# A change to a kernel

A Trainium2 kernel in raw Bass. Each change is traced through the code before it is run; then its result is given, and at the end why.

## The inputs

From the reference program:

~~~python
kernel_name = 'mk_sandwich_d1_jaxref_r4_c8e2fa'
_drawn_inputs = setup_inputs
def setup_inputs(seed: int=0):
    np.random.seed(seed)
    _w = jnp.asarray
    def _L0_attn_setup():
        import jax, jax.numpy as jnp
        import numpy as np
        B, N, D = (2, 512, 256)
        H = 16
        HD = D // H
        ROPE_BASE = 10000.0
        def _rotate_half(t):
            t = t.reshape(*t.shape[:-1], -1, 2)
            x1, x2 = (t[..., 0], t[..., 1])
            return jnp.stack((-x2, x1), axis=-1).reshape(*t.shape[:-2], -1)
        def _apply_rope(t, cos, sin):
            return t * cos + _rotate_half(t) * sin
        key = jax.random.key(seed)
        ks = jax.random.split(key, 5)
        s = 0.02
        return {'x': jax.random.normal(ks[0], (B, N, D), dtype=jnp.float32), 'qkv_w': jax.random.normal(ks[1], (3 * D, D), dtype=jnp.float32) * s, 'qkv_b': jax.random.normal(ks[2], (3 * D,), dtype=jnp.float32) * s, 'proj_w': jax.random.normal(ks[3], (D, D), dtype=jnp.float32) * s, 'proj_b': jax.random.normal(ks[4], (D,), dtype=jnp.float32) * s}
    _L0_attn_in = _L0_attn_setup()
    def _L0_ffn_setup():
        import jax, jax.numpy as jnp
        import numpy as np
        D_MODEL, D_FF, RANK = (256, 1024, 64)
        B, S = (4, 1024)
        key = jax.random.key(seed)
        ks = jax.random.split(key, 7)
        return {'x': jax.random.normal(ks[0], (B, S, D_MODEL), dtype=jnp.float32), 'U1': jax.random.normal(ks[1], (D_MODEL, RANK), dtype=jnp.float32) * 0.02, 'V1': jax.random.normal(ks[2], (RANK, D_FF), dtype=jnp.float32) * 0.02, 'b1': jnp.zeros((D_FF,), dtype=jnp.float32), 'U2': jax.random.normal(ks[3], (D_FF, RANK), dtype=jnp.float32) * 0.02, 'V2': jax.random.normal(ks[4], (RANK, D_MODEL), dtype=jnp.float32) * 0.02, 'b2': jnp.zeros((D_MODEL,), dtype=jnp.float32)}
    _L0_ffn_in = _L0_ffn_setup()
    _d = {'L0_attn_x': _L0_attn_in['x'], 'L0_attn_qkv_w': _L0_attn_in['qkv_w'], 'L0_attn_qkv_b': _L0_attn_in['qkv_b'], 'L0_attn_proj_w': _L0_attn_in['proj_w'], 'L0_attn_proj_b': _L0_attn_in['proj_b'], 'L0_ffn_U1': _L0_ffn_in['U1'], 'L0_ffn_V1': _L0_ffn_in['V1'], 'L0_ffn_b1': _L0_ffn_in['b1'], 'L0_ffn_U2': _L0_ffn_in['U2'], 'L0_ffn_V2': _L0_ffn_in['V2'], 'L0_ffn_b2': _L0_ffn_in['b2']}
    _x0 = _d['L0_attn_x']
    _d['L0_attn_x'] = jax.random.normal(jax.random.fold_in(jax.random.key(seed), 1), (8, 1024, 256), dtype=_x0.dtype)
    del _x0
    return _d
def setup_inputs(seed=0):
    import zlib
    import numpy as np
    out = dict(_drawn_inputs(seed))
    spreads = {'L0_ffn_b1': (0.0, 0.1), 'L0_ffn_b2': (0.0, 0.1)}
    factors = {'L0_ffn_U1': 3.368, 'L0_ffn_V1': 3.797}
    for name, (base, spread) in spreads.items():
        noise = np.random.default_rng([zlib.crc32(name.encode()), seed]).standard_normal(out[name].shape)
        drawn = base * np.exp(spread * noise) if base else spread * noise
        out[name] = jnp.asarray(drawn.astype(out[name].dtype))
    for name, factor in factors.items():
        out[name] = (out[name] * factor).astype(out[name].dtype)
    return out
~~~

## The kernel

This version passes the check below. Parts that the changes do not touch are left out, as marked.

~~~python
import numpy as np
import concourse.bass as bass
from concourse import mybir
from contextlib import ExitStack
class Sig:
    def __init__(self, handle):
        self.h, self.n = handle, 0
    def now(self):
        return self, self.n
class Line:
    def __init__(self):
        self.steps, self.seen = [], {}
    def wait(self, *events):
        for e in events:
            if e is None:
                continue
            sig, value = e
            if value > self.seen.get(id(sig), 0):
                self.seen[id(sig)] = value
                self.steps.append((None, sig, value))
    def do(self, fn, sig=None, inc=1):
        self.steps.append((fn, sig, inc))
        if sig is None:
            return None
        sig.n += inc
        return sig, sig.n
    def run(self, eng):
        for fn, sig, value in self.steps:
            if fn is None:
                eng.wait_ge(sig.h, value)
            else:
                ins = fn(eng)
                if sig is not None:
                    ins.then_inc(sig.h, value)
def block_kernel(nc, x, w_qkv, b_qk, b_v, w_proj, b_proj, u1, v1, b1, u2, v2, b2,
                 tab_cos, tab_sin, tri, eye, out):
    fp32, bf16, fp32r = mybir.dt.float32, mybir.dt.bfloat16, mybir.dt.float32r
    ALU, ACT, AX = mybir.AluOpType, mybir.ActivationFunctionType, mybir.AxisListType
    NB, NT, D, FF, RK = 8, 1024, 256, 1024, 64
    NG = 4 * NB
    TERMS_Q, TERMS_K = (0, 0, 0, 1, 1, 2), (0, 1, 2, 0, 1, 0)
    EPS = 1e-5
    SLOTS = 12
    LAG = 3
    LEAD = 15
    LOAD = 21
    WIDTHS = [(0, 0), (0, 1), (0, 2), (0, 3)] + [(1, j) for j in range(8)]
    MAXES = [(3, 0), (2, 0), (1, 0), (0, 0), (4, 0), (5, 0), (6, 0), (7, 0), (7, 1), (6, 1), (5, 1), (4, 1)]
    split = nc.dram_tensor("split_parts", (2, 3, 2, 16, 16, NT), bf16, kind="Internal").ap()
    mid = nc.dram_tensor("block_mid", (NB * NT, D), fp32, kind="Internal").ap()
    x_rows = x.rearrange("b (t p) d -> b p t d", p=128)
    mid_rows = mid.rearrange("(c t p) d -> c p t d", p=128, t=4)
    out_rows = out.rearrange("b (c t p) d -> (b c) p t d", p=128, t=4)
    with ExitStack() as ctx:
        def sem(name):
            return Sig(ctx.enter_context(nc.semaphore(name)))
        with ExitStack() as mem:
            def sb(name, shape, dt=fp32):
                return mem.enter_context(nc.sbuf_tensor(name, shape, dt))
            X = [sb(f"X{i}", [128, 8, D]) for i in range(3)]
            XH = sb("XH", [128, 4, D])
            XT = sb("XT", [128, 2, NT])
            EO = sb("EO", [128, 4, 512])
            TA = sb("TA", [128, 2, 512])
            TB = sb("TB", [128, 2, 512])
            PARTS = sb("PARTS", [128, 3, 4, 512], bf16)
            QK = [sb(f"QK{i}", [99, 2, 4, NT], bf16) for i in range(3)]
            V = [sb(f"V{i}", [128, 8, 16, 17]) for i in range(2)]
            PB = [sb(f"PB{i}", [128, 4, 512]) for i in range(4)]
            OT = [sb(f"OT{i}", [128, 512]) for i in range(2)]
            AT = sb("AT", [128, 8, D])
            ATT = sb("ATT", [128, 2, 512])
            Y = sb("Y", [128, 4, D])
            WQ = sb("WQ", [128, 2, 768])
            WP = sb("WP", [128, 2, D])
            BQ = sb("BQ", [128, 4])
            BQS = sb("BQS", [128, 4])
            BV = sb("BV", [128, 2])
            BVW = sb("BVW", [128, 2, 128])
            BP = sb("BP", [128, D])
            COS = sb("COS", [128, NT])
            SIN = sb("SIN", [128, NT])
            TRI = sb("TRI", [128, 512])
            IDF = sb("IDF", [128, 128])
            IDB = sb("IDB", [128, 128], bf16)
            HALF = sb("HALF", [128, 4])
            ST = sb("ST", [128, 4, 6])
            MV = sb("MV", [128, 4, 2])
            VE = sb("VE", [128, 4])
            RS = sb("RS", [128, 4])
            NM = sb("NM", [128, 4])
            ST2 = sb("ST2", [128, 4, 6])
            MV2 = sb("MV2", [128, 4, 2])
            VE2 = sb("VE2", [128, 4])
            RS2 = sb("RS2", [128, 4])
            NM2 = sb("NM2", [128, 4])
            RC = sb("RC", [128, 4, 4])
            M = [sb(f"M{i}", [128, 4, 8]) for i in range(2)]
            MB = [sb(f"MB{i}", [128, 4, 4]) for i in range(2)]
            NR = sb("NR", [128, 32])
            NS = [sb(f"NS{i}", [128, 96], bf16) for i in range(2)]
            NSROW = [sb(f"NSROW{i}", [96, 128], bf16) for i in range(2)]
            MX = [mem.enter_context(nc.psum_tensor(f"MX{i}", [128, 512], fp32)) for i in range(3)]
            SS = [mem.enter_context(nc.psum_tensor(f"SS{i}", [128, 512], fp32)) for i in range(3)]
            PV = mem.enter_context(nc.psum_tensor("PV", [128, 512], fp32))
            MI = mem.enter_context(nc.psum_tensor("MI", [128, 512], fp32))
            pe, dve, act, pool, sp = (Line() for _ in range(5))
            s_wt = sem("s_weights")
            s_x = [sem(f"s_x{i}") for i in range(3)]
# ... lines 110 to 128 left out
            s_pv = sem("s_pv")
            s_ot = sem("s_out_copy")
            s_y = sem("s_y")
            s_yn = sem("s_ynorm")
            s_pw2 = sem("s_pow2")
            s_res = sem("s_residual")
            s_mid = sem("s_mid")
            def dma(dst, src, sig):
                return sp.do(lambda e: e.dma_start(dst, src), sig, 16)
            dma(X[0][:, :, :], x_rows[0], s_x[0])
            for dst, src in ((IDF[:, :], eye), (WQ[:, :, :], w_qkv.rearrange("(k p) n -> p k n", p=128)),
                             (BQ[:, :], b_qk), (COS[:, :], tab_cos), (SIN[:, :], tab_sin),
                             (BV[:, :], b_v), (TRI[:, :], tri),
                             (WP[:, :, :], w_proj.rearrange("(k p) n -> p k n", p=128)),
                             (BP[:, :], b_proj.partition_broadcast(128))):
                ev_w = dma(dst, src, s_wt)
            dma(X[1][:, :, :], x_rows[1], s_x[1])
            dve.do(lambda e: e.memset(HALF[:, :], -0.5), s_cst)
            for q in QK:
# ... lines 148 to 165 left out
            ev = {"misc": None, "mx": [None] * 3, "pb": [None] * 4, "pair": 0}
            def normed(free, stat, mv, ve, rs, nm, s_pw, src, sig):
                for j in range(4):
                    e1 = dve.do(lambda e, j=j: e.bn_stats(stat[:, j, :], src(j)), sig)
                dve.wait(e1)
                for j in range(4):
                    e1 = dve.do(lambda e, j=j: e.bn_aggr(mv[:, j, :], stat[:, j, :]), sig)
                dve.wait(e1)
                e2 = dve.do(lambda e: e.tensor_scalar(ve[:, :], mv[:, :, 1], EPS, None, ALU.add), sig)
                dve.wait(free)
                pool.wait(e2, free)
                return pool.do(lambda e: e.tensor_tensor(rs[:, :], ve[:, :], HALF[:, :], ALU.pow), s_pw)
# ... lines 178 to 181 left out
            def prep(b):
                xb = X[b % 3]
                cell = {}
                def ln(c):
                    def start():
                        dve.wait(cell["x"])
                        cell["pow"] = normed(ev.get("xh"), ST, MV, VE, RS, NM, s_pow, lambda j: xb[:, 4 * c + j, :], s_ln)
                    def rest():
                        dve.wait(cell["pow"])
                        e1 = dve.do(lambda e: e.scalar_tensor_tensor(
                            out=NM[:, :], in0=MV[:, :, 0], scalar=-1.0, in1=RS[:, :],
                            op0=ALU.mult, op1=ALU.mult), s_ln)
                        act.wait(e1, cell.get("xh_free"))
                        for j in range(4):
                            ev["xh"] = cell["xh"] = act.do(lambda e, j=j: e.activation(
                                XH[:, j, :], xb[:, 4 * c + j, :], ACT.Identity,
                                scale=RS[:, j:j + 1], bias=NM[:, j:j + 1]), s_xh)
                    return (start, None), (rest, None)
                def xt(c, k):
                    def start():
                        pe.wait(cell["xh"], ev["misc"])
                        for j in range(4):
                            fn = (lambda e, j=j: e.transpose(MI[:, 128 * j:128 * j + 128],
                                                             XH[:, j, 128 * k:128 * k + 128], IDF[:, :]))
                            cell["xh_free"] = pe.do(fn, s_mi if j == 3 else None)
                    def finish():
                        act.wait(cell["xh_free"], v_done.get(b - 1))
                        ev["misc"] = cell["xt", c] = act.do(lambda e: e.activation(
                            XT[:, k, 512 * c:512 * c + 512], MI[:, :], ACT.Copy), s_mia)
                    return start, finish
                def qk(c, m):
                    def start():
                        pe.wait(cell["xt", c], ev["misc"])
                        for k in range(2):
                            fn = (lambda e, k=k: e.matmul(
                                MI[:, :], WQ[:, k, 128 * m:128 * m + 128], XT[:, k, 512 * c:512 * c + 512],
                                start=(k == 0), stop=(k == 1)))
                            cell["qk"] = pe.do(fn, s_mi if k == 1 else None)
                    def finish():
                        act.wait(cell["qk"], ev.get(("eo", m // 2)))
                        ev["misc"] = cell["eo", m] = act.do(lambda e: e.activation(
                            EO[:, m, :], MI[:, :], ACT.Identity, bias=BQS[:, m:m + 1],
                            scale=0.25 if m < 2 else 1.0), s_mia)
                    return start, finish
                def bc(tab, c):
                    return tab[:, 512 * c:512 * c + 512].unsqueeze(1).to_broadcast([128, 2, 512])
                def rope(c, p, n):
                    pair = EO[:, 2 * p:2 * p + 2, :]
                    def start():
                        if n == 0:
                            pool.wait(cell["eo", 2 * p], cell["eo", 2 * p + 1], ev.get("rope"))
                            cell["r"] = pool.do(lambda e: e.tensor_tensor(TA[:, :, :], pair, bc(COS, c), ALU.mult), s_rope)
                        elif n == 1:
                            cell["r"] = pool.do(lambda e: e.tensor_tensor(TB[:, :, :], pair, bc(SIN, c), ALU.mult), s_rope)
                        elif n == 2:
                            pool.wait(cell["r"])
                            pool.do(lambda e: e.tensor_tensor(EO[:, 2 * p, :], TA[:, 0, :], TB[:, 1, :], ALU.subtract), s_rope)
                            ev["rope"] = cell["rr", p] = pool.do(lambda e: e.tensor_tensor(
                                EO[:, 2 * p + 1, :], TA[:, 1, :], TB[:, 0, :], ALU.add), s_rope)
                    return start, None
                def parts(c, p, n):
                    pair = EO[:, 2 * p:2 * p + 2, :]
                    def part(s):
                        return PARTS[:, s, 2 * p:2 * p + 2, :]
                    def start():
                        if n == 0:
                            dve.wait(cell["rr", p], ev.get(("parts", p)))
                            cell["c", p] = dve.do(lambda e: e.tensor_copy(part(0), pair), s_cast)
                        elif n == 1:
                            pool.wait(cell["c", p])
                            cell["c", p] = pool.do(lambda e: e.tensor_tensor(pair, pair, part(0), ALU.subtract), s_rope)
                        elif n == 2:
                            dve.wait(cell["c", p])
                            cell["c", p] = dve.do(lambda e: e.tensor_copy(part(1), pair), s_cast)
                        elif n == 3:
                            pool.wait(cell["c", p])
                            ev["eo", p] = cell["c", p] = pool.do(
                                lambda e: e.tensor_tensor(part(2), pair, part(1), ALU.subtract), s_rope)
                        else:
                            sp.wait(cell["c", p], load_done.get(4 * (b - 2) + 3), ev.get(("parts", p)))
                            for s in range(3):
                                for a in range(2):
                                    dst = split[b % 2, s, p, :, 8 * a:8 * a + 8, 512 * c:512 * c + 512]
                                    ev["parts", p] = part_done[b, p, c] = dma(
                                        dst.rearrange("h f t -> h f t"), PARTS[:, s, 2 * p + a, :], s_out[p])
                    return start, None
                def values(j0):
                    def start():
                        pe.wait(cell["xt", 0], cell["xt", 1], ev["misc"])
                        for j in (j0, j0 + 1):
                            for k in range(2):
                                fn = (lambda e, j=j, k=k: e.matmul(
                                    MI[:, 256 * (j - j0):256 * (j - j0) + 256], XT[:, k, 128 * j:128 * j + 128],
                                    WQ[:, k, 512:768], start=(k == 0), stop=(k == 1)))
                                cell["v"] = pe.do(fn, s_mi if (j, k) == (j0 + 1, 1) else None)
                        if j0 == 6:
                            v_done[b] = cell["v"]
                    def finish():
                        act.wait(cell["v"], ev.get(("pv", b - 2)))
                        ev["misc"] = ev["v", b] = act.do(lambda e: e.activation(
                            V[b % 2][:, j0:j0 + 2, :, 0:16],
                            MI[:, :].rearrange("p (j h d) -> p j h d", j=2, h=16), ACT.Copy), s_mia)
                    return start, finish
                def load():
                    if b >= 2:
                        sp.wait(ev.get(("res", b - 3)))
                        dma(xb[:, :, :], x_rows[b], s_x[b % 3])
                    cell["x"] = s_x[b % 3].now()
                idle = (lambda: None, None)
                l0, l1 = ln(0), ln(1)
                units = [l0[0], idle, idle, l0[1], idle, idle, xt(0, 0), xt(0, 1), l1[0]]
                for c in range(2):
                    units += [qk(c, 0), qk(c, 1), rope(c, 0, 0), qk(c, 2), rope(c, 0, 1), qk(c, 3), rope(c, 0, 2)]
                    units += ([l1[1]] if c == 0 else []) + [rope(c, 1, n) for n in range(3)]
                    for n in range(5):
                        if n == 0 and c == 0:
                            units += [parts(c, 0, n), xt(1, 0), parts(c, 1, n), xt(1, 1)]
                        else:
                            units += [parts(c, 0, n), parts(c, 1, n)]
                return (load, None), units, [values(j) for j in (0, 2, 4, 6)]
            def load_group(g):
                b, slot = g // 4, g % 3
                h0 = 4 * (g % 4)
                sp.wait(*(part_done[b, p, c] for p in range(2) for c in range(2)), ev.get(("qk", g - 3)))
                r = QK[slot]
                def rows(which, row, s0, n, same):
                    src = split[b % 2, s0, which, h0:h0 + 4, :, :].rearrange("h f t -> f h t")
                    for i in range(n):
                        if not same:
                            src = split[b % 2, s0 + i, which, h0:h0 + 4, :, :].rearrange("h f t -> f h t")
                        dma(r[row + 16 * i:row + 16 * i + 16, which, :, :], src, s_ld[slot])
                for t in range(6):
                    rows(0, 16 * t, TERMS_Q[t], 1, True)
                    rows(1, 16 * t, TERMS_K[t], 1, True)
                load_done[g] = s_ld[slot].now()
            max_ev = {}
            shift_done = {}
            def max_piece(g, s, h):
                t, part = MAXES[s]
                r = QK[g % 3]
                i = (48 * g + 4 * s + h) % 3
                k0 = 512 * part if t >= 4 else 0
                n = 512 if (t >= 4 and part == 0) else 128 * (t % 4 + 1)
                diag = t < 4 or part == 1
                pe.wait(load_done[g], ev["mx"][i])
                e1 = pe.do(lambda e: e.matmul(MX[i][:, 0:n], r[0:96, 0, h, 128 * t:128 * t + 128],
                                              r[0:96, 1, h, k0:k0 + n], start=True, stop=True), s_mx)
                dve.wait(e1, ev.get(("chain", g - 2)))
                acc = MB[g % 2][:, h, t - 4:t - 3] if part else M[g % 2][:, h, t:t + 1]
                if diag:
                    ev["mx"][i] = max_ev[g] = dve.do(lambda e: e.tensor_tensor_reduce(
                        MX[i][:, 0:n], MX[i][:, 0:n], TRI[:, 512 - n:512], 1.0, -3.0e38, ALU.add, ALU.max, acc), s_mv)
                else:
                    ev["mx"][i] = max_ev[g] = dve.do(lambda e: e.tensor_reduce(acc, MX[i][:, 0:n], AX.X, ALU.max), s_mv)
            def chain(g):
                m, mb, ns, row = M[g % 2], MB[g % 2], NS[g % 2], NSROW[g % 2]
                cell = {}
                flat = m[:, :, :].rearrange("p h t -> p (h t)")
                def start():
                    dve.wait(max_ev[g], ev.get(("ns", g - 2)))
                    e1 = dve.do(lambda e: e.tensor_tensor(m[:, :, 4:8], m[:, :, 4:8], mb[:, :, :], ALU.max), s_mc)
                    dve.wait(e1)
                    e1 = dve.do(lambda e: e.tensor_scalar(ns[:, 0:32], flat, -1.0, None, ALU.mult), s_mc)
                    dve.wait(e1)
                    e1 = ev["chain", g] = dve.do(lambda e: e.scalar_tensor_tensor(
                        out=NR[:, :], in0=flat, scalar=-1.0, in1=ns[:, 0:32], op0=ALU.mult, op1=ALU.subtract), s_mc)
                    dve.wait(e1)
                    e1 = dve.do(lambda e: e.tensor_copy(ns[:, 32:64], NR[:, :]), s_mc)
                    dve.wait(e1)
                    cell["ns"] = dve.do(lambda e: e.tensor_tensor(ns[:, 64:96], NR[:, :], ns[:, 32:64], ALU.subtract), s_mc)
                def turn():
                    pe.wait(cell["ns"], ev["misc"])
                    cell["t"] = ev["ns", g] = pe.do(lambda e: e.transpose(
                        MI[0:96, 0:64].bitcast(bf16), ns[:, :], IDB[:, :]), s_mi)
                def finish():
                    act.wait(cell["t"], shift_done.get(g - 2))
                    ev["misc"] = e1 = act.do(lambda e: e.activation(row[:, :], MI[0:96, 0:64].bitcast(bf16), ACT.Copy), s_mia)
                    sp.wait(e1, ev.get(("qk", g - 3)))
                    for s in range(3):
                        shift_done[g] = dma(QK[g % 3][96 + s:97 + s, 0, :, :].rearrange("a h (t p) -> a (h t) p", p=128),
                                            row[32 * s:32 * s + 32, :], s_sh[g % 3])
                return (start, None), (turn, finish)
            st_count = [0]
            def score(g, s, h):
# ... lines 366 to 375 left out
                if s == SLOTS - 1:
                    ev["qk", g] = e1
                act.wait(e1, ev["pb"][(SLOTS * g + s) % 4])
                ev["ss", i] = e2 = act.do(lambda e: e.activation(
                    buf[:, h, 0:w], SS[i][:, 0:w], ACT.Exp), s_ex)
                ev["p", g, s] = e2
                if h == 3 and j >= 4 * c:
                    pool.wait(e2)
                    ev["p", g, s] = pool.do(lambda e: e.affine_select(
                        buf[:, :, 0:128], buf[:, :, 0:128], pattern=[[0, 4], [1, 128]], base=0,
                        channel_multiplier=-1, compare_op=ALU.is_ge, fill=0.0), s_sel)
            ot_count = [0]
            def product(g, s):
                c, j = WIDTHS[s]
                off = max(0, 128 * (j - 4 * c))
                w = 512 - off
                k = (SLOTS * g + s) % 4
                buf, b = PB[k], g // 4
                pe.wait(ev["p", g, s], ev["v", b], ev.get("pvbank"), s_pv0.now())
                for h in range(4):
                    e1 = pe.do(lambda e, h=h: e.matmul(
                        PV[32 * h:32 * h + 17, off:512], V[b % 2][:, j, 4 * (g % 4) + h, :], buf[:, h, 0:w],
                        start=(j == 0), stop=(j == 4 * c + 3)), s_pv if h == 3 else None)
                ev["pb"][k] = e1
                if s == SLOTS - 1 and g % 4 == 3:
                    ev["pv", b] = e1
                if j == 4 * c + 3:
                    o = OT[ot_count[0] % 2]
                    n = ot_count[0]
                    ot_count[0] += 1
                    act.wait(e1, ev.get(("ot", n - 2)))
                    e2 = ev["pvbank"] = act.do(lambda e: e.activation(o[:, :], PV[:, :], ACT.Copy), s_ot)
                    def start():
                        pe.wait(e2, ev["misc"])
                        for q in range(4):
                            ev["ot", n] = pe.do(lambda e, q=q: e.transpose(
                                MI[:, 128 * q:128 * q + 128], o[:, 128 * q:128 * q + 128], IDF[:, :]),
                                s_mi if q == 3 else None)
                    def finish():
                        v4 = MI[:, :].rearrange("p (q h d) -> p q h d", q=4, h=4)
                        dve.wait(ev["ot", n], ev.get(("att", c)))
                        e3 = dve.do(lambda e: e.reciprocal(RC[:, :, :].unsqueeze(3), v4[:, :, :, 16:17]), s_y)
                        dve.wait(e3)
                        h0 = 64 * (g % 4)
                        ev["misc"] = ev["at", b, c] = dve.do(lambda e: e.tensor_tensor(
                            AT[:, 4 * c:4 * c + 4, h0:h0 + 64].rearrange("p q (h d) -> p q h d", h=4),
                            v4[:, :, :, 0:16], RC[:, :, :].unsqueeze(3).to_broadcast([128, 4, 4, 16]), ALU.mult), s_y)
                    return start, finish
                return None
            def post(b, c):
                cell = {}
                def turn(k):
                    def start():
                        pe.wait(ev["at", b, c], ev["misc"])
                        for q in range(4):
                            cell["t"] = pe.do(lambda e, q=q: e.transpose(
                                MI[:, 128 * q:128 * q + 128], AT[:, 4 * c + q, 128 * k:128 * k + 128], IDF[:, :]),
                                s_mi if q == 3 else None)
                        ev["att", c] = cell["t"]
                    def finish():
                        act.wait(cell["t"], ev.get("attfree"))
                        ev["misc"] = cell["att"] = act.do(lambda e: e.activation(ATT[:, k, :], MI[:, :], ACT.Copy), s_mia)
                    return start, finish
                def proj(q0):
                    def start():
                        pe.wait(cell["att"], ev["misc"])
                        for q in (q0, q0 + 1):
                            for k in range(2):
                                cell["p"] = pe.do(lambda e, q=q, k=k: e.matmul(
                                    MI[:, 256 * (q - q0):256 * (q - q0) + 256], ATT[:, k, 128 * q:128 * q + 128],
                                    WP[:, k, :], start=(k == 0), stop=(k == 1)),
                                    s_mi if (q, k) == (q0 + 1, 1) else None)
                        ev["attfree"] = cell["p"]
                    def finish():
                        dve.wait(cell["p"], ev.get("yfree"))
                        for q in (q0, q0 + 1):
                            ev["misc"] = cell["y"] = dve.do(lambda e, q=q: e.tensor_tensor(
                                Y[:, q, :], MI[:, 256 * (q - q0):256 * (q - q0) + 256], BP[:, :], ALU.add), s_y)
                    return start, finish
                def norm():
                    def start():
                        dve.wait(cell["y"])
                        cell["pow"] = normed(ev.get("yn"), ST2, MV2, VE2, RS2, NM2, s_pw2, lambda j: Y[:, j, :], s_y)
                    def rest():
                        dve.wait(cell["pow"])
                        e1 = dve.do(lambda e: e.scalar_tensor_tensor(
                            out=NM2[:, :], in0=MV2[:, :, 0], scalar=-1.0, in1=RS2[:, :],
                            op0=ALU.mult, op1=ALU.mult), s_y)
                        act.wait(e1)
                        for j in range(4):
                            ev["yn"] = cell["y"] = act.do(lambda e, j=j: e.activation(
                                Y[:, j, :], Y[:, j, :], ACT.Identity,
                                scale=RS2[:, j:j + 1], bias=NM2[:, j:j + 1]), s_yn)
                    return (start, None), (rest, None)
                def residual(j0):
                    def start():
                        pool.wait(cell["y"])
                        ev["res", b] = pool.do(lambda e: e.tensor_tensor(
                            Y[:, j0:j0 + 2, :], Y[:, j0:j0 + 2, :], X[b % 3][:, 4 * c + j0:4 * c + j0 + 2, :], ALU.add), s_res)
                        if j0 == 2:
                            sp.wait(ev["res", b], ev.get("yfree"))
                            ev["yfree"] = dma(mid_rows[2 * b + c], Y[:, :, :], s_mid)
                    return start, None
                idle = (lambda: None, None)
                n0, n1 = norm()
                return [turn(0), turn(1), idle, proj(0), proj(2), n0, idle, n1, idle, residual(0), residual(2)]
            jobs = {}
            def plan(t, unit):
                jobs.setdefault(t, []).append(unit)
            def spread(units, t0, t1):
                for n, u in enumerate(units):
                    plan(t0 + (t1 - t0) * n // len(units), u)
            per = 4 * SLOTS
            early = {}
            first = []
            for b in range(NB):
                load, qk_units, v_units = prep(b)
                if b < 2:
                    first.append(load)
                else:
                    early[per * (b - 1) - 24] = load[0]
                if b == 0:
                    first += qk_units + v_units
                else:
                    spread(qk_units, per * (b - 1) - 20, per * (b - 1) + 23)
                    spread(v_units, per * (b - 1) + 24, per * (b - 1) + 44)
                spread(post(b, 0), per * b + 3 * SLOTS + 4 + LAG + 1, per * b + per + 2)
                spread(post(b, 1), per * b + per + LAG + 1, per * b + per + LAG + 1 + 12)
            pending = []
            def finish():
                while pending:
                    f = pending.pop()
                    if f:
                        f()
            def run(unit):
                finish()
                unit[0]()
                pending.append(unit[1])
            for u in first:
                run(u)
            finish()
            loads = {SLOTS * g - LOAD: g for g in range(NG)}
            queue = []
            last = SLOTS * NG + LAG + 1 + 16
            for t in range(-LEAD, last):
                for due in sorted(k for k in jobs if k <= t):
                    queue += jobs.pop(due)
                if t == -LEAD:
                    for tt in sorted(k for k in loads if k < -LEAD):
                        load_group(loads.pop(tt))
                if t in early:
                    early[t]()
                if t in loads:
                    load_group(loads.pop(t))
                g, s = divmod(t, SLOTS)
                gm, sm = divmod(t + LEAD, SLOTS)
                gp, sp_ = divmod(t - LAG, SLOTS)
                busy, maxing, multiplying = 0 <= g < NG, 0 <= gm < NG, 0 <= gp < NG
                def filler():
                    if queue:
                        run(queue.pop(0))
                after = None
                for h in range(4):
                    if busy:
                        score(g, s, h)
                    if h in (1, 3):
                        finish()
                    if maxing:
                        max_piece(gm, sm, h)
                    if h in (0, 2) or (queue and queue[0][1] is None):
                        filler()
                    if h == 1 and multiplying:
                        after = product(gp, sp_)
                if after:
                    queue.insert(0, after)
                if maxing and sm == SLOTS - 1:
                    a, bb = chain(gm)
                    a[0]()
                    queue.insert(1, bb)
            while queue:
                run(queue.pop(0))
            finish()
            sp.wait(s_mid.now())
            with nc.Block() as block:
                block.sync(sp.run)
                block.tensor(pe.run)
                block.vector(dve.run)
                block.scalar(act.run)
                block.gpsimd(pool.run)
        with ExitStack() as mem:
            def sb(name, shape, dt=fp32):
                return mem.enter_context(nc.sbuf_tensor(name, shape, dt))
            NP = NB
            X1 = [sb(f"F_X{i}", [128, 2, 4, D]) for i in range(5)]
            FXH = [sb(f"F_XH{i}", [128, 4, D]) for i in range(4)]
            FXT = sb("F_XT", [128, 2, 512])
            FP = [sb(f"F_P{i}", [128, 512], fp32r) for i in range(4)]
            H = [sb(f"F_H{i}", [128, 2, 8, 512]) for i in range(2)]
            FQ = [sb(f"F_Q{i}", [128, 512]) for i in range(2)]
            FY = [sb(f"F_Y{i}", [128, 2, 4, D]) for i in range(2)]
# ... lines 576 to 583 left out
            IDF = sb("F_IDF", [128, 128])
            HALF = sb("F_HALF", [128, 4])
            ST = sb("F_ST", [128, 4, 6])
            MV = sb("F_MV", [128, 4, 2])
            VE = sb("F_VE", [128, 4])
            RS = sb("F_RS", [128, 4])
            NM = sb("F_NM", [128, 4])
# ... lines 591 to 596 left out
            def ps(name):
                return mem.enter_context(nc.psum_tensor(name, [128, 512], fp32))
            TP, PP, QP = ps("F_TP"), ps("F_PP"), ps("F_QP")
            GP = [ps(f"F_GP{i}") for i in range(3)]
            YP = [ps(f"F_YP{i}") for i in range(2)]
# ... lines 602 to 608 left out
            f_o = [sem(f"f_out{i}") for i in range(2)]
            def dma(dst, src, sig):
                return sp.do(lambda e: e.dma_start(dst, src), sig, 16)
            def load_x(i):
                for a in range(2):
                    e = dma(X1[i % 5][:, a, :, :], mid_rows[2 * i + a], f_x[i % 5])
                return e
# ... lines 616 to 626 left out
            dma(B2[:, :], b2.partition_broadcast(128), f_w)
            sp.wait(e_c)
            for a in range(2):
                e_w = dma(V2[64 * a:64 * a + 64, 256 * a:256 * a + 256], v2, f_w)
# ... lines 631 to 638 left out
            def front(i, a):
# ... lines 640 to 642 left out
                def s0():
                    dve.wait(x_ev[i])
                    for j in range(4):
                        e1 = dve.do(lambda e, j=j: e.bn_stats(ST[:, j, :], xs[:, a, j, :]), f_ln)
                    dve.wait(e1)
                    for j in range(4):
                        e1 = dve.do(lambda e, j=j: e.bn_aggr(MV[:, j, :], ST[:, j, :]), f_ln)
                    dve.wait(e1)
                    e1 = dve.do(lambda e: e.tensor_scalar(VE[:, :], MV[:, :, 1], EPS, None, ALU.add), f_ln)
                    pool.wait(e1)
                    cell["pow"] = pool.do(lambda e: e.tensor_tensor(RS[:, :], VE[:, :], HALF[:, :], ALU.pow), f_pow)
                def s1():
                    dve.wait(cell["pow"])
                    e1 = dve.do(lambda e: e.scalar_tensor_tensor(
                        out=NM[:, :], in0=MV[:, :, 0], scalar=-1.0, in1=RS[:, :],
                        op0=ALU.mult, op1=ALU.mult), f_ln)
                    dve.wait(e1, ev.get(("t", n - 4)))
                    for j in range(4):
                        cell["xh"] = dve.do(lambda e, j=j: e.tensor_scalar(
                            FXH[n % 4][:, j, :], xs[:, a, j, :], RS[:, j:j + 1], NM[:, j:j + 1], ALU.mult, ALU.add), f_xh)
                def turn(k):
                    def f():
                        pe.wait(cell["xh"], ev.get("xt"))
                        for j in range(4):
                            ev["t"] = ev["t", n] = pe.do(lambda e, j=j: e.transpose(
                                TP[:, 128 * j:128 * j + 128], FXH[n % 4][:, j, 128 * k:128 * k + 128], IDF[:, :]),
                                f_t if j == 3 else None)
                        act.wait(ev["t"], ev.get("u1"))
                        ev["xt"] = act.do(lambda e: e.activation(FXT[:, k, :], TP[:, :], ACT.Copy), f_xt)
                    return f
                def s4():
                    pe.wait(ev["xt"], ev.get("pp"))
                    for k in range(2):
                        ev["u1"] = pe.do(lambda e, k=k: e.matmul(
                            PP[:, :], U1[:, k, :], FXT[:, k, :], start=(k == 0), stop=(k == 1)), f_u1 if k else None)
                    p = FP[n % 4]
                    dve.wait(ev["u1"], ev.get(("v1", n - 4)))
                    e1 = dve.do(lambda e: e.tensor_copy(p[:, :], PP[:, :]), f_r)
                    dve.wait(e1)
                    ev["pp"] = ev["p", n] = dve.do(lambda e: e.tensor_tensor(
                        p[64:128, :], PP[64:128, :], p[64:128, :].bitcast(fp32), ALU.subtract), f_s)
                return [s0, s1], [turn(0), turn(1), s4]
            gelus = [0]
            def up(i, a, f):
                n = 2 * i + a
                m = gelus[0] % 3
                gelus[0] += 1
                p = FP[n % 4]
                pe.wait(ev["p", n], ev.get(("g", m)))
                pe.do(lambda e: e.matmul(GP[m][:, :], V1A[:, 128 * f:128 * f + 128], p[:, :], start=True, stop=False))
                e1 = ev["v1", n] = pe.do(lambda e: e.matmul(
                    GP[m][:, :], V1B[:, 128 * f:128 * f + 128], p[:, :], start=False, stop=True), f_v1)
                act.wait(e1, ev.get(("u2", i - 2)))
                ev["g", m] = ev["h", i, f] = act.do(lambda e: e.activation(
                    H[i % 2][:, a, f, :], GP[m][:, :], ACT.Gelu_apprx_tanh, bias=B1[:, f:f + 1]), f_g)
            def down(i, f):
                pe.wait(ev["h", i, f], ev.get("q"))
                for a in range(2):
                    e1 = pe.do(lambda e, a=a: e.matmul(
                        QP[64 * a:64 * a + 64, :], U2[:, f, :], H[i % 2][:, a, f, :], start=(f == 0), stop=(f == 7)),
                        f_u2 if (f, a) == (7, 1) else None)
                if f == 7:
                    ev["u2", i] = e1
                    dve.wait(e1, ev.get(("v2", i - 2)))
                    ev["q"] = ev["q", i] = dve.do(lambda e: e.tensor_copy(FQ[i % 2][:, :], QP[:, :]), f_q)
            def back(i):
                cell = {}
                y = FY[i % 2]
                def rows(j):
                    def f():
                        pe.wait(ev["q", i], ev.get(("yp", j % 2)))
                        e1 = ev["v2", i] = pe.do(lambda e: e.matmul(
                            YP[j % 2][:, :], FQ[i % 2][:, 128 * j:128 * j + 128], V2[:, :], start=True, stop=True), f_v2)
                        dve.wait(e1, ev.get(("o", i - 2)))
                        ev["yp", j % 2] = cell["y"] = dve.do(lambda e: e.tensor_tensor(
                            y[:, :, j, :], YP[j % 2][:, :].rearrange("p (a d) -> p a d", a=2),
                            B2[:, :].unsqueeze(1).to_broadcast([128, 2, D]), ALU.add), f_y)
                    return f
                def n0():
                    dve.wait(cell["y"])
                    for r in range(8):
                        e1 = dve.do(lambda e, r=r: e.bn_stats(ST2[:, r, :], y[:, r // 4, r % 4, :]), f_yn)
                    dve.wait(e1)
                    for r in range(8):
                        e1 = dve.do(lambda e, r=r: e.bn_aggr(MV2[:, r, :], ST2[:, r, :]), f_yn)
                    dve.wait(e1)
                    e1 = dve.do(lambda e: e.tensor_scalar(VE2[:, :], MV2[:, :, 1], EPS, None, ALU.add), f_yn)
                    pool.wait(e1)
                    cell["pow"] = pool.do(lambda e: e.tensor_tensor(RS2[:, :], VE2[:, :], HALF2[:, :], ALU.pow), f_p2)
                def n1():
                    dve.wait(cell["pow"])
                    e1 = dve.do(lambda e: e.scalar_tensor_tensor(
                        out=NM2[:, :], in0=MV2[:, :, 0], scalar=-1.0, in1=RS2[:, :],
# ... lines 736 to 743 left out
                    for a, e2 in ((0, cell["n"]), (1, e1)):
                        pool.wait(e2)
                        e3 = pool.do(lambda e, a=a: e.tensor_tensor(
                            y[:, a, :, :], y[:, a, :, :], X1[i % 5][:, a, :, :], ALU.add), f_res)
                        sp.wait(e3)
                        ev["o", i] = dma(out_rows[2 * i + a], y[:, a, :, :], f_o[i % 2])
                    if i + 5 < NP:
# ... lines 751 to 759 left out
            for i in range(NP + 2):
# ... lines 761 to 765 left out
                for k in range(8):
# ... lines 767 to 770 left out
                    if 0 <= i - 1 < NP:
                        down(i - 1, k)
            sp.wait(f_o[0].now(), f_o[1].now())
            with nc.Block() as block:
                block.sync(sp.run)
# ... lines 776 to 779 left out
def kernel(**inputs):
# ... lines 781 to 784 left out
    H, HD, N = 16, 16, 1024
    def pairs(w):
        return [w.reshape(H, HD // 2, 2, -1)[:, :, p].reshape(128, -1) for p in range(2)]
# ... lines 788 to 794 left out
    given = {
# ... lines 796 to 807 left out
        "tab_cos": np.tile(np.cos(angle).T.astype(np.float32), (H, 1)),
        "tab_sin": np.tile(np.sin(angle).T.astype(np.float32), (H, 1)),
# ... lines 810 to 813 left out
    for name, v in given.items():
        v = np.ascontiguousarray(v)
        arrays[name] = v
        args.append(nc.dram_tensor(name, v.shape, mybir.dt.from_np(v.dtype), kind="ExternalInput").ap())
    out = nc.dram_tensor("out", (8, 1024, 256), mybir.dt.float32, kind="ExternalOutput").ap()
# ... lines 819 to 822 left out
~~~

## The check

Each version is built for the chip and then run in the instruction-level simulator with its race detector on. The run must end, and the outputs must be finite and agree with the reference within bounds. A version can fail by a data race, a semaphore race, a deadlock, NaN or inf, wrong values, a read of memory that it has not written, or a refusal by the build. The simulator fills memory that was never written with NaN and refuses most reads of bytes that still belong to an earlier tile.

## Change 1, to the kernel above

~~~diff
--- before.py
+++ after.py
@@ -67,10 +67,10 @@
             QK = [sb(f"QK{i}", [99, 2, 4, NT], bf16) for i in range(3)]
             V = [sb(f"V{i}", [128, 8, 16, 17]) for i in range(2)]
             PB = [sb(f"PB{i}", [128, 4, 512]) for i in range(4)]
-            OT = [sb(f"OT{i}", [128, 512]) for i in range(2)]
+            OT = [sb(f"OT{i}", [128, 512]) for i in range(1)]
             AT = sb("AT", [128, 8, D])
             ATT = sb("ATT", [128, 2, 512])
-            Y = sb("Y", [128, 4, D])
+            YS = [sb(f"Y{i}", [128, 4, D]) for i in range(2)]
             WQ = sb("WQ", [128, 2, 768])
             WP = sb("WP", [128, 2, D])
             BQ = sb("BQ", [128, 4])
@@ -89,11 +89,8 @@
             VE = sb("VE", [128, 4])
             RS = sb("RS", [128, 4])
             NM = sb("NM", [128, 4])
-            ST2 = sb("ST2", [128, 4, 6])
-            MV2 = sb("MV2", [128, 4, 2])
-            VE2 = sb("VE2", [128, 4])
-            RS2 = sb("RS2", [128, 4])
-            NM2 = sb("NM2", [128, 4])
+            YSTAT = [(sb(f"YST{i}", [128, 4, 6]), sb(f"YMV{i}", [128, 4, 2]), sb(f"YVE{i}", [128, 4]),
+                      sb(f"YRS{i}", [128, 4]), sb(f"YNM{i}", [128, 4])) for i in range(2)]
             RC = sb("RC", [128, 4, 4])
             M = [sb(f"M{i}", [128, 4, 8]) for i in range(2)]
             MB = [sb(f"MB{i}", [128, 4, 4]) for i in range(2)]
@@ -132,7 +129,7 @@
             s_yn = sem("s_ynorm")
             s_pw2 = sem("s_pow2")
             s_res = sem("s_residual")
-            s_mid = sem("s_mid")
+            s_mid = [sem(f"s_mid{i}") for i in range(2)]
             def dma(dst, src, sig):
                 return sp.do(lambda e: e.dma_start(dst, src), sig, 16)
             dma(X[0][:, :, :], x_rows[0], s_x[0])
@@ -282,23 +279,26 @@
                             V[b % 2][:, j0:j0 + 2, :, 0:16],
                             MI[:, :].rearrange("p (j h d) -> p j h d", j=2, h=16), ACT.Copy), s_mia)
                     return start, finish
-                def load():
+                def start_load():
                     if b >= 2:
                         sp.wait(ev.get(("res", b - 3)))
                         dma(xb[:, :, :], x_rows[b], s_x[b % 3])
                     cell["x"] = s_x[b % 3].now()
-                idle = (lambda: None, None)
+                load = (start_load, None)
                 l0, l1 = ln(0), ln(1)
-                units = [l0[0], idle, idle, l0[1], idle, idle, xt(0, 0), xt(0, 1), l1[0]]
+                at = [(0, 1, l0[0]), (3, 1, l0[1]), (4, 1, l1[0]), (5, 0, xt(0, 0)), (6, 0, xt(0, 1)), (7, 1, l1[1])]
                 for c in range(2):
-                    units += [qk(c, 0), qk(c, 1), rope(c, 0, 0), qk(c, 2), rope(c, 0, 1), qk(c, 3), rope(c, 0, 2)]
-                    units += ([l1[1]] if c == 0 else []) + [rope(c, 1, n) for n in range(3)]
-                    for n in range(5):
-                        if n == 0 and c == 0:
-                            units += [parts(c, 0, n), xt(1, 0), parts(c, 1, n), xt(1, 1)]
-                        else:
-                            units += [parts(c, 0, n), parts(c, 1, n)]
-                return (load, None), units, [values(j) for j in (0, 2, 4, 6)]
+                    z = 17 * c
+                    at += [(z + 7, 0, qk(c, 0)), (z + 8, 0, qk(c, 1)), (z + 10, 0, qk(c, 2)), (z + 11, 0, qk(c, 3))]
+                    at += [(z + 9 + n, 1, rope(c, 0, n)) for n in range(3)]
+                    at += [(z + 13 + n, 1, rope(c, 1, n)) for n in range(3)]
+                    at += [(z + 13, 3, parts(c, 0, 0)), (z + 17, 3, parts(c, 1, 0)), (z + 16, 1, parts(c, 0, 1)),
+                           (z + 18, 1, parts(c, 1, 1)), (z + 18, 3, parts(c, 0, 2)), (z + 19, 1, parts(c, 0, 3)),
+                           (z + 20, 3, parts(c, 1, 2)), (z + 21, 1, parts(c, 1, 3)), (z + 21, 3, parts(c, 0, 4)),
+                           (z + 23, 3, parts(c, 1, 4))]
+                at += [(13, 0, xt(1, 0)), (14, 0, xt(1, 1))]
+                at += [(30 + j, 0, values(j)) for j in (0, 2, 4, 6)]
+                return load[0], at
             def load_group(g):
                 b, slot = g // 4, g % 3
                 h0 = 4 * (g % 4)
@@ -400,10 +400,10 @@
                 if s == SLOTS - 1 and g % 4 == 3:
                     ev["pv", b] = e1
                 if j == 4 * c + 3:
-                    o = OT[ot_count[0] % 2]
+                    o = OT[0]
                     n = ot_count[0]
                     ot_count[0] += 1
-                    act.wait(e1, ev.get(("ot", n - 2)))
+                    act.wait(e1, ev.get(("ot", n - 1)))
                     e2 = ev["pvbank"] = act.do(lambda e: e.activation(o[:, :], PV[:, :], ACT.Copy), s_ot)
                     def start():
                         pe.wait(e2, ev["misc"])
@@ -424,6 +424,8 @@
                 return None
             def post(b, c):
                 cell = {}
+                Y = YS[c]
+                ST2, MV2, VE2, RS2, NM2 = YSTAT[c]
                 def turn(k):
                     def start():
                         pe.wait(ev["at", b, c], ev["misc"])
@@ -447,7 +449,7 @@
                                     s_mi if (q, k) == (q0 + 1, 1) else None)
                         ev["attfree"] = cell["p"]
                     def finish():
-                        dve.wait(cell["p"], ev.get("yfree"))
+                        dve.wait(cell["p"], ev.get(("yfree", c)))
                         for q in (q0, q0 + 1):
                             ev["misc"] = cell["y"] = dve.do(lambda e, q=q: e.tensor_tensor(
                                 Y[:, q, :], MI[:, 256 * (q - q0):256 * (q - q0) + 256], BP[:, :], ALU.add), s_y)
@@ -455,7 +457,7 @@
                 def norm():
                     def start():
                         dve.wait(cell["y"])
-                        cell["pow"] = normed(ev.get("yn"), ST2, MV2, VE2, RS2, NM2, s_pw2, lambda j: Y[:, j, :], s_y)
+                        cell["pow"] = normed(ev.get(("yn", c)), ST2, MV2, VE2, RS2, NM2, s_pw2, lambda j: Y[:, j, :], s_y)
                     def rest():
                         dve.wait(cell["pow"])
                         e1 = dve.do(lambda e: e.scalar_tensor_tensor(
@@ -463,7 +465,7 @@
                             op0=ALU.mult, op1=ALU.mult), s_y)
                         act.wait(e1)
                         for j in range(4):
-                            ev["yn"] = cell["y"] = act.do(lambda e, j=j: e.activation(
+                            ev["yn", c] = cell["y"] = act.do(lambda e, j=j: e.activation(
                                 Y[:, j, :], Y[:, j, :], ACT.Identity,
                                 scale=RS2[:, j:j + 1], bias=NM2[:, j:j + 1]), s_yn)
                     return (start, None), (rest, None)
@@ -473,34 +475,31 @@
                         ev["res", b] = pool.do(lambda e: e.tensor_tensor(
                             Y[:, j0:j0 + 2, :], Y[:, j0:j0 + 2, :], X[b % 3][:, 4 * c + j0:4 * c + j0 + 2, :], ALU.add), s_res)
                         if j0 == 2:
-                            sp.wait(ev["res", b], ev.get("yfree"))
-                            ev["yfree"] = dma(mid_rows[2 * b + c], Y[:, :, :], s_mid)
+                            sp.wait(ev["res", b], ev.get(("yfree", c)))
+                            ev["yfree", c] = dma(mid_rows[2 * b + c], Y[:, :, :], s_mid[c])
                     return start, None
-                idle = (lambda: None, None)
                 n0, n1 = norm()
-                return [turn(0), turn(1), idle, proj(0), proj(2), n0, idle, n1, idle, residual(0), residual(2)]
-            jobs = {}
-            def plan(t, unit):
-                jobs.setdefault(t, []).append(unit)
-            def spread(units, t0, t1):
-                for n, u in enumerate(units):
-                    plan(t0 + (t1 - t0) * n // len(units), u)
+                z = per * b + (46 if c == 0 else 52)
+                return [(z, 2, turn(0)), (z + 1, 2, turn(1)), (z + 3 - c, 2, proj(0)), (z + 4, 2, proj(2)),
+                        (z + 5, 3, n0), (z + 8, 3, n1), (z + 10, 3, residual(0)), (z + 11, 3, residual(2))]
             per = 4 * SLOTS
-            early = {}
-            first = []
+            jobs, early = {}, {}
+            def plan(t, h, unit):
+                jobs.setdefault((t, h), []).append(unit)
             for b in range(NB):
-                load, qk_units, v_units = prep(b)
+                load, units = prep(b)
                 if b < 2:
-                    first.append(load)
+                    load()
                 else:
-                    early[per * (b - 1) - 24] = load[0]
+                    early[per * (b - 1) - 24] = load
                 if b == 0:
-                    first += qk_units + v_units
+                    first = [u for _, _, u in sorted(units, key=lambda u: u[:2])]
                 else:
-                    spread(qk_units, per * (b - 1) - 20, per * (b - 1) + 23)
-                    spread(v_units, per * (b - 1) + 24, per * (b - 1) + 44)
-                spread(post(b, 0), per * b + 3 * SLOTS + 4 + LAG + 1, per * b + per + 2)
-                spread(post(b, 1), per * b + per + LAG + 1, per * b + per + LAG + 1 + 12)
+                    for t, h, u in units:
+                        plan(per * (b - 1) - 20 + t, h, u)
+                for c in range(2):
+                    for t, h, u in post(b, c):
+                        plan(t, h, u)
             pending = []
             def finish():
                 while pending:
@@ -515,13 +514,10 @@
                 run(u)
             finish()
             loads = {SLOTS * g - LOAD: g for g in range(NG)}
-            queue = []
-            last = SLOTS * NG + LAG + 1 + 16
-            for t in range(-LEAD, last):
-                for due in sorted(k for k in jobs if k <= t):
-                    queue += jobs.pop(due)
-                if t == -LEAD:
-                    for tt in sorted(k for k in loads if k < -LEAD):
+            last = max(t for t, _ in jobs) + 1
+            for t in range(-20, last):
+                if t == -20:
+                    for tt in sorted(k for k in loads if k < t):
                         load_group(loads.pop(tt))
                 if t in early:
                     early[t]()
@@ -531,9 +527,6 @@
                 gm, sm = divmod(t + LEAD, SLOTS)
                 gp, sp_ = divmod(t - LAG, SLOTS)
                 busy, maxing, multiplying = 0 <= g < NG, 0 <= gm < NG, 0 <= gp < NG
-                def filler():
-                    if queue:
-                        run(queue.pop(0))
                 after = None
                 for h in range(4):
                     if busy:
@@ -542,20 +535,19 @@
                         finish()
                     if maxing:
                         max_piece(gm, sm, h)
-                    if h in (0, 2) or (queue and queue[0][1] is None):
-                        filler()
+                    for unit in jobs.pop((t, h), []):
+                        run(unit)
                     if h == 1 and multiplying:
                         after = product(gp, sp_)
-                if after:
-                    queue.insert(0, after)
+                        if after:
+                            plan(t + 1, 2, after)
                 if maxing and sm == SLOTS - 1:
                     a, bb = chain(gm)
                     a[0]()
-                    queue.insert(1, bb)
-            while queue:
-                run(queue.pop(0))
+                    plan(t + 1, 2, bb)
             finish()
-            sp.wait(s_mid.now())
+            assert not jobs
+            sp.wait(s_mid[0].now(), s_mid[1].now())
             with nc.Block() as block:
                 block.sync(sp.run)
                 block.tensor(pe.run)
~~~

### Trace

1. The hunks, in order.
 - OT goes from two buffers to one. Y becomes YS[0..1]. The ST2/MV2/VE2/RS2/NM2 set becomes YSTAT[0..1].
 - s_mid becomes a list of two semaphores.
 - prep: the unit list becomes (step, h, unit) triples, and values join them.
 - product: o = OT[0], with the wait on ("ot", n-1).
 - post: Y and the statistics are chosen by c; the keys become ("yfree", c) and ("yn", c); the units get fixed places.
 - Scheduler: the queue is gone, jobs are keyed (t, h), t starts at -20, and after and bb are planned at (t+1, 2). An assert on jobs is added and the final wait covers both s_mid entries.

2. Space. OT loses 2048 bytes per partition. Y gains 4096. One statistics set is 4*(24+8+4+4+4) = 176 bytes. Net growth is about 2.2 KiB. Printed buffers in KiB: X 24, XH 4, XT 8, EO 8, TA 4, TB 4, PARTS 12, QK 3*16 = 48, V 2*8.5 = 17, PB 32, OT 2, AT 8, ATT 4, YS 8, WQ 6, WP 2, BVW 1, BP 1, COS 4, SIN 4, TRI 2, IDF 0.5, IDB 0.25. Running: 24, 28, 36, 44, 48, 52, 64, 112, 129, 161, 163, 171, 175, 183, 189, 191, 192, 193, 197, 201, 203, 203.75. Small ones in bytes: BQ 16, BQS 16, BV 8, HALF 16, ST 96, MV 32, VE, RS, NM 48, YSTAT 352, RC 64, M 256, MB 128, NR 128, NS 384, NSROW 512: 2056. Total is 208640 + 2056 = 210696 bytes, against about 208 KiB = 212992. It fits by about 2,100 bytes; even 32-byte padding of some fifteen small tensors adds only a few hundred.

3. Name order in the schedule code. `z = per * b + ...` in post reads per, which is assigned before the loop that calls post. The lambda variables c and Y are parameters or locals of post. `load, units = prep(b)` matches `return load[0], at`. start_load for b < 2 records s_x[b].now(), 16 each, as before. v_done and max_ev are closures in the enclosing scope. The sorting key u[:2] avoids comparing functions.

4. Block 0's order in first. Sorted by (t, h): l0[0] (0,1), l0[1] (3,1), l1[0] (4,1), xt(0,0) (5,0), xt(0,1) (6,0), qk(0,0) (7,0), l1[1] (7,1), qk(0,1) (8,0), rope(0,0,0) (9,1), qk(0,2) (10,0), rope 1 (10,1), qk(0,3) (11,0), rope 2 (11,1), and so on.
 Is l1[0] before xt a hazard? l1[0] runs normed with free = ev["xh"], so RS is rewritten after the four activations of l0[1]; NM is rewritten in l1[1] after dve.wait(free). cell["xh"] at xt(0,*) is still chunk 0's event, since l1[1] comes at (7,1). l1[1] waits cell["xh_free"], set by xt(0,1) start: closed.

5. rope(c,1,0) at (13,1) needs eo 2 and 3, made by qk(0,2) and qk(0,3), whose finish runs at the next run(). xt(1,0) at (13,0) precedes it, so all are finished. rope(c,0,0) at (9,1) reads cell["eo",1]: qk(0,1) at (8,0) has finish pending, and run(rope) calls finish() first. Closed.
 TA and TB reuse: rope(0,1,0) at (13,1) waits ev["rope"], set by rope(0,0,2) at (11,1).

6. Parts, c = 0: parts(0,0) at (13,3) needs ("rr",0) from (11,1): set. parts(0,1) at (16,1), parts(0,2) at (18,3), parts(0,3) at (19,1), parts(0,4) at (21,3). For p = 1: rr from (15,1), parts(1,0) (17,3), (18,1), (20,3), (21,1), (23,3). Each pair is increasing.
 Chunk 1 has z = 17: qk(1,0) at (24,0), whose finish waits ev["eo",0], set at (19,1). qk(1,2) at (27,0), eo 1 set at (21,1). xt(1,1) at (14,0) precedes (24,0).
 parts(1,0,0) at (30,3) waits ev["parts",0], the DMA of (21,3). parts(1,1,4) is at (40,3).
 At (35,1) and (36,3) etc. the cell["c",p] chain holds. At shared (t,h), order of insertion only mixes p = 0 and p = 1.

7. EO writes and parts(…,3): qk(1,0) overwrites EO[0] after Pool's subtraction; in-place parts(1) is earlier on Pool, and the DVE cast part(1) was waited on by Pool. Closed by `act.wait(cell["qk"], ev.get(("eo", m // 2)))`.

8. XT: xt(b+1) finish waits v_done.get(b-1). values(6) is at (36,0); qk's last read of XT is at (28,0), earlier on TensorE. The next block's xt is 48 steps later: at (53,0). v_done is set at 36. values(0) at (30,0) follows xt(1,1). Closed.
 values uses WQ and writes V[b%2] after ev("pv", b-2). For block b, values run at 48(b-1)-20+30..36 = 48b-38..48b-32. The last product of block b-2 is at t-LAG = 48(b-1)-1, so t = 48b-46. Key set before: closed. ev["v",b] at product t = 48b+3: set.

9. Load order: the last of them, part_done[b,1,1], is planned at local 40, so t = 48b-68+40 = 48b-28 at h 3. All four keys exist. For b = 0, loads below -20 are g = 0 (-21); popped at t = -20. g = 1 is at -9. Max pieces start at t = -15. ev ("qk", g-3): load_group(g) at 12g-21; score of g-3 ends at 12(g-3)+11 = 12g-25, so present.
 Does load_done.get(4*(b-2)+3) exist at parts 4? Block b: earliest t = 48b-68+21 = 48b-47; load of group 4b-5 at 12(4b-5)-21 = 48b-81. Present.
 early: 48(b-1)-24, smallest is 24 for b = 2. cell["x"] is used at 48(b-1)-20, after it. ev ("res", b-3): post(b-3,1) residual(2) at 48(b-3)+52+11 = 48b-81; load at 48b-72. Present, and c = 1's residuals follow c = 0's on Pool (46+11 = 57 < 62). Closed.

10. Block 1 starts at t = 48*0-20 = -20, h 1, so the start of range covers it. At t = -20 divmod gives gm = -1 (t+15 = -5): not maxing. Good.

11. chain(g): max pieces end at t = 12g-4; a runs there, and bb goes to (12g-3, 2). Its finish runs at the next finish(), h = 3 of that step. Score(g,0) at 12g needs shift_done, set at 12g-3. Score's lines are partly left out but its needed keys exist earlier than that. Previously the insertion at position 1 ran about as late.
 chain start waits ("ns", g-2), set. M rewritten by g waits ("chain", g-2): max of g begins 12g-15, chain(g-2) at 12g-28. But "chain" event is the third operation; later operations read only NR and ns. mb reads are earlier. Closed.
 NR across successive chains is ordered by dve.wait on its last reader? cell["ns"] of g-1 reads NR; the NR write of g follows twelve steps of DVE. dve.wait(max_ev) concerns later s_mv increments on an in-order engine; unchanged in this respect.

12. product: the completing WIDTHS are s = 3 and s = 11. At t = 12g+6 and 12g+14, after goes to (t+1, 2). Its finish runs at h = 3 or earlier. With OT one buffer: n's copy at t, wait on ("ot", n-1), which is set by start at t_prev+1; the gap is 8 or 4 steps. Set before. PV's next write waits pvbank. Closed.
 The MI bank has one event ev["misc"], and run() always finishes the prior unit before start, so each start waits the current evacuator. A finish(None) unit leaves it unchanged.

13. Collision of after with post: last product of chunk 0 for group 4b+3 is s = 3: t = 12(4b+3)+3+3 = 48b+42, after at (48b+43, 2), finish by 48b+43 h 3. post(b,0) turn(0) at 48b+46. Good. Chunk 1: t = 48b+50, after at (48b+51,2); post(b,1) at 48b+52. ev["at",b,1] exists.
 ev["att",c]: AT chunk c next written by group 4(b+1): t = 48(b+1)+7 or 48(b+1)+15; turn(1) at 48b+47 or 53. Set.

14. post c = 1: proj(0) at z+2, = 54; turn(1) at 53. c = 0: proj(0) at z+3 = 49, proj(2) 50, ev["attfree"] from proj(2) set at 50 before turn at 52. proj(2) needs cell["att"], only turn(1)'s event; ACT's in-order increments of s_mia cover turn(0). Does cell["y"] exist at n0 (z+5, 3)? proj(2) finish ran by then. n1 at z+8 h 3, residual z+10 and z+11. Overlap of the two halves: c = 0 n0 51, n1 54, residual 56, 57; c = 1 n0 57, n1 60, 62, 63. Separate tiles.

15. s_pw2, s_y and s_yn are shared by both halves, but each has one incrementing engine. s_yn is ACT, s_pw2 Pool, s_y DVE. s_mid split: each s_mid[c] has DMA of block b after the SP wait on ("yfree", c), so at most one is in flight per semaphore. Final waits: 8*16 = 128 each. f-phase reads follow the block.
 In normed, ("yn", c) of the prior block is the free for RS2; old NM2 reads are covered by dve.wait(free).

16. Y overwritten: proj finish waits ("yfree", c). ACT's in-place normalisation reads Y after e1, which follows DVE's n0 on s_y; Pool waits cell["y"], the last of four. Pool residual(2) then SP waits ev["res"] on s_res. Between, residual(0) of another half cannot intervene wrongly, since 56/57 and 62/63 are consecutive.

17. Deadlock test. SP is in-order: at any step its waits concern events of engines programmed earlier in the same generation order, since every event exists before it is waited on. Every wait names a value recorded earlier in generation, so a generation-order execution satisfies all. The new order of `now()` waits (s_pv0) is the same kind. No cycle.

18. assert not jobs: last = max(t)+1 at planning time. Max is post(7,1) residual at 48*7+63 = 399. after units: last product at 48*7+50 = 386, planned 387. Chain's last at 12*31-4+1 = 369. All popped. Are keys with h in 0..3 visited? Yes; planned at t+1 never earlier than the loop. Negative keys begin at -20. h = 2 for after planned at t+1, fine.
 load_group with loads at -9, 3, ...: all visited.

19. Same-slot order: (t, 2) may hold post's turn first and later a planned after or bb. Chunk 0's post at 46, 47, 49, 50; bb at 12g-3, = 45 mod 12, i.e. 48b+45, 57; after at 12g+7 (43, 55) and 12g+15 (51). Post c = 1 at 52, 53, 54, 56. No clash. At 48b+30-ish values at h 0 is separate from h 2. The jobs.pop list is not extended mid-loop for its own key.

20. DVE race with no wait: parts at h 3 against max at the same step touch separate buffers. PARTS part(1) and part(2) rewrite: the n = 0 wait on ("parts", p) covers the six DMAs of the prior chunk, and SP's in-line wait keeps s_out[p] to one set. Part(2) is written by Pool after a DVE event following that wait: transitively ordered. First chunk of b+1 comes after (40,3): 48+13 = 61. Closed.

21. Weighing. No fault was met. The riskiest new access is OT[0] overwritten by the ACT copy, closed by `act.wait(e1, ev.get(("ot", n - 1)))`, whose event exists four or eight steps before. Space comes second, with about 2.2 KiB spare. The left-out part of score could hold a lookup that the new times disturb, but shift_done is set three steps ahead. The forecast is a pass.

Verdict before the run: it passes the check (chance of passing: 84 in 100).

### Result

The version passed the check.

## Why change 1 passed

A near version failed with a data race:

~~~text
RaceCondition: Single-core race (core 0)
READ(Y) without proper synchronization with prior op WRITE(Y) which is Pool instruction #114, but this READ is only synchronized with Pool instructions through #108.
Prior Instruction I-18988 :  PL TensorTensor wait:S[s_ynorm]>=4 out=[dt.float32@Y_set:[[1024, 128], [1, 512]]] in=[dt.float32@Y_set:[[1024, 128], [1, 512]], dt.float32@X0_set:[[2048, 128], [1, 512]]] op=AluOpType.add  update:S[s_residual]++1
Current Instruction I-11107 : DVE BNStats wait:S[s_y]>=36 out=[dt.float32@ST2_set:[[24, 128], [1, 6]]] in=[dt.float32@Y_set:[[1024, 128], [1, 256]]]  update:S[s_y]++1
Prior Instruction Traceback:
  File 
~~~

From that version to this one (the hunks that bear on the fault; 6 others are left out):

~~~diff
--- before.py
+++ after.py
@@ -68,8 +68,8 @@
             V = [sb(f"V{i}", [128, 8, 16, 17]) for i in range(2)]
             PB = [sb(f"PB{i}", [128, 4, 512]) for i in range(4)]
-            OT = [sb(f"OT{i}", [128, 512]) for i in range(2)]
+            OT = [sb(f"OT{i}", [128, 512]) for i in range(1)]
             AT = sb("AT", [128, 8, D])
             ATT = sb("ATT", [128, 2, 512])
-            Y = sb("Y", [128, 4, D])
+            YS = [sb(f"Y{i}", [128, 4, D]) for i in range(2)]
             WQ = sb("WQ", [128, 2, 768])
             WP = sb("WP", [128, 2, D])
@@ -428,4 +425,6 @@
             def post(b, c):
                 cell = {}
+                Y = YS[c]
+                ST2, MV2, VE2, RS2, NM2 = YSTAT[c]
                 def turn(k):
                     def start():
@@ -451,5 +450,5 @@
                         ev["attfree"] = cell["p"]
                     def finish():
-                        dve.wait(cell["p"], ev.get("yfree"))
+                        dve.wait(cell["p"], ev.get(("yfree", c)))
                         for q in (q0, q0 + 1):
                             ev["misc"] = cell["y"] = dve.do(lambda e, q=q: e.tensor_tensor(
@@ -477,6 +476,6 @@
                             Y[:, j0:j0 + 2, :], Y[:, j0:j0 + 2, :], X[b % 3][:, 4 * c + j0:4 * c + j0 + 2, :], ALU.add), s_res)
                         if j0 == 2:
-                            sp.wait(ev["res", b], ev.get("yfree"))
-                            ev["yfree"] = dma(mid_rows[2 * b + c], Y[:, :, :], s_mid)
+                            sp.wait(ev["res", b], ev.get(("yfree", c)))
+                            ev["yfree", c] = dma(mid_rows[2 * b + c], Y[:, :, :], s_mid[c])
                     return start, None
                 n0, n1 = norm()
~~~

The tight place is the overlap of the two halves in `post`. For block b, c = 0 runs `n0` at 48b+51, `n1` at 54 and its residuals at 56 and 57. c = 1 runs `proj(0)` at 54, `proj(2)` at 56 and `n0` at 57. The second half therefore fills its tile before the first half has stored its own. `Y = YS[c]` keeps them apart, and `("yfree", c)` orders each tile against its own earlier DMA.

The near version has the same schedule with one Y. When c = 1's `proj` finishes call `ev.get("yfree")`, c = 0's store is not yet recorded, so the lookup finds nothing in block 0.

The message fits this. Its Pool write reads X0 and waits `S[s_ynorm]>=4`, which is c = 0's residual, likely `residual(0)`. Its BNStats waits `S[s_y]>=36`. Counting DVE increments in block 0 gives 8 for the first chunk's four finishes, 8 for the second's, 4 + 4 for proj, 9 for c = 0's `normed` and 1 for its `rest`. That sum is 34, and the next group's finish at 55 adds 2, making 36: c = 1's `n0`. No wait on `s_residual` stands before it.

The rule comes from the message and the code: a conflicting cross-engine access needs a wait or a barrier that covers the other engine's access, directly or through a chain, as `("yfree", c)` does through SP's wait on `ev["res", b]` before the DMA.

On a chip. No chip run of this version is shown, and a pass in the simulator leaves that open.

The trace in hindsight. The forecast was right. Step 14 decided it: it recounted both halves, saw them overlap and closed on separate tiles. Step 15 closed the split of `s_mid`.

False details:
- Step 6, "(36,3)": nothing is planned there; the unit is at (36,1).
- Step 6, "only mixes p = 0 and p = 1": no two `parts` units share a slot; the shared slots pair one with a `post` unit, as at (48b+51, 3), where block b+2's `parts(0, 1, 4)` meets c = 0's `n0`. The two are independent.
- Step 8, "xt(b+1) finish waits v_done.get(b-1)": block b+1 waits `v_done.get(b)`.
- Step 19, "At 48b+30-ish values": 30 to 36 are local steps; block b's `values` run at 48b-38 to 48b-32, as step 8 has it. They are at h 0 all the same.
- Step 21, "exists four or eight steps before": the transposes are recorded three or seven steps before the next copy.

Step 21 ranked OT as riskiest, while the near version failed on Y. Step 11's remark on the old queue was a guess, and its use of `shift_done` in `score` rested on left-out lines. The pass settles the space doubt and the lookup in `score` for the simulator.

To carry over. When a schedule change lets two halves overlap, find for each shared buffer whether the event that frees it is already recorded when the wait is generated: a lookup that finds nothing, or an older event, adds no order, so unless another wait or a barrier covers the other engine's access, directly or through a chain, the halves need separate buffers and keys, or places in the schedule that record the event first, as with `ATT` and `attfree`.
